# Geometric self-attention, cross-attention and capacity-limited expert layer with normalisation

A Trainium2 kernel in raw Bass, and a series of changes to it. Each change is traced through the code, then its result is given.

A batch loop of eight trips runs self-attention with a line-geometry bias, cross-attention, normalisation and routing, with one program per engine. PE results pass through eight PSUM banks split into three rings, and `d_ready`/`d_done`, `a_ready`/`a_done` and `o_ready`/`o_done` count their filling and emptying. Pool computes inverse square roots and scatters token rows to expert slots in DRAM, and a second loop runs 32 experts, four per trip. A last loop of eight trips gathers four expert rows per token, adds the shared part, normalises and stores. DVE orders its own dependent instructions through `vec_step` and `fin_step`, waiting after each instruction that `step` or `fin` marks.

## The inputs

The reference program's inputs, by name, type and shape:

~~~text
x: float32 [8, 256, 256]
ctx_768: float32 [8, 256, 192]
L0_attn_Wqkv: float32 [768, 256]
L0_attn_bqkv: float32 [768]
L0_attn_W1w: float32 [64, 256]
L0_attn_W2w: float32 [64, 256]
L0_attn_W1r: float32 [64, 256]
L0_attn_W2r: float32 [64, 256]
L0_attn_bias_scale: float32 [16]
L0_attn_Wout: float32 [256, 256]
L0_attn_bout: float32 [256]
L0_xattn_w_q: float32 [256, 1024]
L0_xattn_w_kv: float32 [192, 2048]
L0_xattn_w_out: float32 [1024, 256]
L0_xattn_b_out: float32 [256]
L0_ffn_gate_w: float32 [32, 256]
L0_ffn_w_gate_up: float32 [32, 256, 256]
L0_ffn_w_down: float32 [32, 128, 256]
L0_ffn_shared_w_gate_up: float32 [256, 256]
L0_ffn_shared_w_down: float32 [128, 256]
~~~

## The kernel

This version passes the check below. Parts that the changes do not touch are left out, as marked.

~~~python
from contextlib import ExitStack
import numpy as np
import concourse.bass as bass
from concourse import mybir
F32 = mybir.dt.float32
BF16 = mybir.dt.bfloat16
U32 = mybir.dt.uint32
ALU = mybir.AluOpType
ACT = mybir.ActivationFunctionType
X = mybir.AxisListType.X
P = 128
B, T, D = 8, 256, 256
TT = T // P
H, DH = 16, 16
XH, XD = 16, 64
C = 192
CP = C // 2
E, K, CAP, I = 32, 4, 256, 128
N = B * T
SLOTS = E * CAP
EPS = 1e-5
NEG = -1e30
RD, RA, RO = 3, 3, 2
GROUPS = H // 4
LOOK = 2
RING = 4
VEC_STEPS = 34
# ... lines 28 to 58 left out
def build(nc, x, xT, ctxT, wall, bias, wout, wq, wkv, wo, gate, wgu, wdn, shgu, shdn, const, out):
    dn, an, on = plan()
    UD, UA, UO = len(dn), len(an), len(on)
    ctx = ExitStack()
    with ctx:
        def sb(name, shape, dt=F32):
            return ctx.enter_context(nc.sbuf_tensor(name, shape, dt))
        def sem(name):
            return ctx.enter_context(nc.semaphore(name))
        bank = [ctx.enter_context(nc.psum_tensor(f"bank{i}", [P, 512], F32)) for i in range(8)]
        slots = nc.dram_tensor("slots", [SLOTS + N * K, D], F32, kind="Internal").ap()
        expert_rows = nc.dram_tensor("expert_rows", [SLOTS, D], F32, kind="Internal").ap()
        def d_bank(*u):
            return bank[dn[u] % RD]
        def a_bank(*u):
            return bank[RD + an[u] % RA]
        def o_bank(*u):
            return bank[RD + RA + on[u] % RO]
# ... lines 77 to 91 left out
        wkv_s = sb("wkv_s", [CP, 2, 2 * XH * XD])
        wo_s = sb("wo_s", [P, 8, D])
        gate_s = sb("gate_s", [P, 2, E])
        shgu_s, shdn_s = sb("shgu_s", [P, 2, 2 * I]), sb("shdn_s", [P, D])
        powers = sb("powers", [P, 2 * TT * H])
        zero = sb("zero", [P, 1024])
        scratch, turn_p, turn_a = sb("scratch", [P, 64]), sb("turn_p", [P, 4]), sb("turn_a", [P, 4])
        xp = sb("xp", [P, 2, T + 1])
        xr = sb("xr", [P, TT, D])
        ct = sb("ct", [CP, 2, T])
        qr = sb("qr", [P, TT * H, 32])
        ka = sb("ka", [P, TT * H, 32])
        kb = sb("kb", [P, TT * H, 32])
# ... lines 105 to 164 left out
        rows_s, gates_s = sb("rows_s", [P, 2, K], U32), sb("gates_s", [P, 2, K])
        acc, yo = y1, oh
        st3, mv3, va3, rv3 = sb("st3", [P, 2, 6]), sb("mv3", [P, 2, 2]), sb("va3", [P, 2]), sb("rv3", [P, 2])
        loaded, zeroed = sem("loaded"), sem("zeroed")
        prepared, pooled = sem("prepared"), sem("pooled")
        xt_loaded, xr_loaded, ctx_loaded = sem("xt_loaded"), sem("xr_loaded"), sem("ctx_loaded")
        xt_used, ctx_used = sem("xt_used"), sem("ctx_used")
        d_ready, d_done = sem("d_ready"), sem("d_done")
        a_ready, a_done = sem("a_ready"), sem("a_done")
        o_ready, o_done = sem("o_ready"), sem("o_done")
        vec_step = sem("vec_step")
        norms_asked, norms_done = sem("norms_asked"), sem("norms_done")
        outer_done, heads_ready = sem("outer_done"), sem("heads_ready")
        probs_ready = sem("probs_ready")
        x1_ready, rowmax_ready = sem("x1_ready"), sem("rowmax_ready")
        x2_ready, top_ready, ew_ready, chosen_ready = (sem("x2_ready"), sem("top_ready"), sem("ew_ready"),
                                                       sem("chosen_ready"))
        sge_ready, sgh_ready = sem("sge_ready"), sem("sgh_ready")
        slots_known, scattered = sem("slots_known"), sem("scattered")
        routed = sem("routed")
        ex_loaded = [sem(f"ex_loaded{s}") for s in range(4)]
# ... lines 186 to 193 left out
        LOADS = 12
        block = ctx.enter_context(nc.Block())
        @block.sync
        def _(sp):
            for dst, src in (
                (cst[:, :], const),
                (wall_s[:, :, :], wall.rearrange("(k p) n -> p k n", p=P)),
                (bias_s[:, :], bias),
                (wkv_s[:, :, :], wkv.rearrange("(k p) n -> p k n", p=CP)),
                (wout_s[:, :, :], wout.rearrange("(k p) n -> p k n", p=P)),
                (wq_s[:, :, :], wq.rearrange("(k p) n -> p k n", p=P)),
                (wo_s[:, :, :], wo.rearrange("(k p) n -> p k n", p=P)),
                (gate_s[:, :, :], gate.rearrange("(k p) n -> p k n", p=P)),
                (shgu_s[:, :, :], shgu.rearrange("(k p) n -> p k n", p=P)),
                (shdn_s[:, :], shdn),
            ):
                sp.dma_start(dst, src).then_inc(loaded, 16)
            sp.wait_ge(prepared, 1)
            rows = 1024 // D
            for c in range(SLOTS // (P * rows)):
                sp.dma_start(slots[c * P * rows:(c + 1) * P * rows, :].rearrange("(p r) n -> p (r n)", p=P),
                             zero[:, :]).then_inc(zeroed, 16)
            with sp.Fori(0, B) as b:
                sp.wait_ge(xt_used, b)
                sp.dma_start(xp[:, :, 1:T + 1], xT[bass.ds(b, 1), :, :].rearrange("o (k p) t -> p (o k) t", p=P)
                             ).then_inc(xt_loaded, 16)
                sp.wait_ge(ctx_used, b)
                sp.dma_start(ct[:, :, :], ctxT[bass.ds(b, 1), :, :].rearrange("o (k p) t -> p (o k) t", p=CP)
                             ).then_inc(ctx_loaded, 16)
                sp.wait_ge(norms_asked, 3 * b)
                sp.dma_start(xr[:, :, :], x[bass.ds(b, 1), :, :].rearrange("o (j p) n -> p (o j) n", p=P)
                             ).then_inc(xr_loaded, 16)
            def load_expert(e, s):
                sp.dma_start(we[:, s, :, :], wgu[e, :, :].rearrange("o (k p) n -> p (o k) n", p=P)
                             ).then_inc(ex_loaded[s], 16)
                sp.dma_start(wd[:, s, :], wdn[e, :, :].rearrange("o p n -> p (o n)")
                             ).then_inc(ex_loaded[s], 16)
            def load_slots(c, s):
                sp.dma_start(xe[:, s, :, :], slots[c, :].rearrange("(k p) n -> p k n", p=P)
                             ).then_inc(ex_loaded[s], 16)
            sp.wait_ge(zeroed, 16 * SLOTS * D // (P * 1024))
            for s in range(4):
                load_expert(slice(s, s + 1), s)
            sp.wait_ge(scattered, 16 * N * K // P)
            for s in range(4):
                load_slots(slice(s * CAP, (s + 1) * CAP), s)
            with sp.Fori(1, E // 4) as i:
                for s in range(4):
                    sp.wait_ge(ye_ready, 4 * i + (s - 3))
                    load_expert(bass.ds(4 * i + s, 1), s)
                    load_slots(bass.ds((4 * i + s) * CAP, CAP), s)
            with sp.Fori(0, N // P // 2) as i:
                for s in range(2):
                    sp.wait_ge(yo_ready, 2 * i + (s + 1))
                    sp.dma_start(out[bass.ds((2 * i + s) * P, P), :], yo[:, s, :]).then_inc(stored[s], 16)
            for s in range(2):
                sp.wait_ge(stored[s], 16 * N // P // 2)
        @block.tensor
        def _(pe):
            pe.wait_ge(loaded, 16 * 10)
            pe.wait_ge(prepared, 12)
            with pe.Fori(0, B) as b:
                ud, ua, uo = pe.snap(b * UD), pe.snap(b * UA), pe.snap(b * UO)
                b16 = pe.snap(b * 16)
                def d_free(*u):
                    pe.wait_ge(d_done, ud + (dn[u] + 1))
                def a_free(*u):
                    pe.wait_ge(a_done, ua + (an[u] + 1))
                def o_free(*u):
                    pe.wait_ge(o_done, uo + (on[u] + 1))
                pe.wait_ge(xt_loaded, 16 * b + 16)
                for j in range(TT):
# ... lines 266 to 306 left out
                for w, src in enumerate((qr, ka, kb)):
                    for j in range(TT):
# ... lines 309 to 313 left out
                        mm.then_inc(a_ready, 1)
                pe.wait_ge(a_done, ua + (an["t", 2, TT - 1] + 1 + RA))
                def scores(h):
                    g, r = h // 4, 32 * (h % 4)
# ... lines 318 to 332 left out
                def turn(h):
                    pe.wait_ge(probs_ready, b16 + (h + 1))
                    d_free("pt", h)
                    for c in range(3):
                        mm = pe.transpose(d_bank("pt", h)[:, c * P:(c + 1) * P],
                                          pr[:, h % RING, c * P:(c + 1) * P], ident)
                    mm.then_inc(d_ready, 1)
                def values(h):
                    pe.wait_ge(d_done, ud + (dn["pt", h] + 1 + RD))
                    if h % 8 == 0:
                        o_free("o", h // 8)
                    for j in range(TT):
                        o = o_bank("o", h // 8)[:, j * P + (h % 8) * DH:j * P + (h % 8 + 1) * DH]
                        for i in range(j + 1):
                            mm = pe.matmul(o, pt[:, h % RING, (j + i) * P:(j + i + 1) * P],
                                           v[:, i, h * DH:(h + 1) * DH], start=(i == 0), stop=(i == j))
                    if h % 8 == 7:
                        mm.then_inc(o_ready, 1)
                for h in range(-LOOK, H + 1):
                    if h + LOOK < H:
                        scores(h + LOOK)
                    if 0 <= h < H:
                        turn(h)
                    if h >= 1:
                        values(h - 1)
                pe.wait_ge(o_done, uo + (on["o", 1] + 1 + RO))
                a_free("ot")
                for j in range(TT):
                    for k in range(2):
                        mm = pe.transpose(a_bank("ot")[:, k * T + j * P:k * T + (j + 1) * P],
                                          oh[:, j, k * P:(k + 1) * P], ident)
                mm.then_inc(a_ready, 1)
                pe.wait_ge(a_done, ua + (an["ot",] + 1 + RA))
                d_free("out")
                for j in range(TT):
# ... lines 368 to 370 left out
                mm.then_inc(d_ready, 1)
                pe.wait_ge(x1_ready, 2 * b + 2)
                d_free("x1t")
                for j in range(TT):
# ... lines 375 to 387 left out
                def scores2(h):
                    r, c = XD * (h % 2), h // 2
                    if c % 2 == 0 and h % 2 == 0:
                        pe.wait_ge(a_done, ua + (an["q", h // 4] + 1 + RA))
                    a_free("s", h)
                    for j in range(TT):
                        mm = pe.matmul(a_bank("s", h)[:, j * T:(j + 1) * T], qt[r:r + XD, c, j * P:(j + 1) * P],
                                       kt2[r:r + XD, c, :], start=True, stop=True)
                    mm.then_inc(a_ready, 1)
                def turn2(h):
                    pe.wait_ge(a_done, ua + (an["s", h] + 1 + RA))
                    d_free("pt2", h)
                    for j in range(TT):
                        for i in range(TT):
                            mm = pe.transpose(d_bank("pt2", h)[:, i * T + j * P:i * T + (j + 1) * P],
                                              pr[:, h % RING, j * T + i * P:j * T + (i + 1) * P], ident)
                    mm.then_inc(d_ready, 1)
                def values2(h):
                    pe.wait_ge(d_done, ud + (dn["pt2", h] + 1 + RD))
                    if h % 4 == 0:
                        o_free("o2", h // 4)
                    for j in range(TT):
                        o = o_bank("o2", h // 4)[:, j * T + (h % 4) * XD:j * T + (h % 4 + 1) * XD]
                        for i in range(TT):
                            mm = pe.matmul(o, pt[:, h % RING, i * T + j * P:i * T + (j + 1) * P],
                                           v2[:, i, h * XD:(h + 1) * XD], start=(i == 0), stop=(i == 1))
                    if h % 4 == 3:
                        mm.then_inc(o_ready, 1)
                for h in range(-LOOK, XH + 1):
                    if h + LOOK < XH:
                        scores2(h + LOOK)
                    if 0 <= h < XH:
                        turn2(h)
                    if h >= 1:
                        values2(h - 1)
                for n in range(4):
                    pe.wait_ge(o_done, uo + (on["o2", n] + 1 + RO))
                    a_free("o2t", n)
                    for c in range(2):
                        for j in range(TT):
                            mm = pe.transpose(a_bank("o2t", n)[:, c * T + j * P:c * T + (j + 1) * P],
                                              o2[:, j, (2 * n + c) * P:(2 * n + c + 1) * P], ident)
                    mm.then_inc(a_ready, 1)
                pe.wait_ge(a_done, ua + (an["o2t", 3] + 1 + RA))
                d_free("out2")
                for j in range(TT):
# ... lines 434 to 472 left out
            pe.wait_ge(d_done, B * UD + RD)
            pe.wait_ge(a_done, B * UA + RA)
            pe.wait_ge(o_done, B * UO + RO)
            with pe.Fori(0, E // 4) as i:
                i4, i48 = pe.snap(4 * i), pe.snap(48 * i)
                def turn_slots(s):
                    pe.wait_ge(ex_loaded[s], i48 + 48)
                    pe.wait_ge(xet_done, i4 + max(s - 1, 0))
                    for k in range(2):
                        for c in range(2):
                            mm = pe.transpose(bank[s % 2][:, k * CAP + c * P:k * CAP + (c + 1) * P],
                                              xe[:, s, c, k * P:(k + 1) * P], ident)
                    mm.then_inc(xet_ready, 1)
                def gate_up(s):
                    pe.wait_ge(xet_done, i4 + (s + 1))
                    pe.wait_ge(he_ready, i4 + max(s - 1, 0))
                    for c in range(2):
                        for k in range(2):
                            mm = pe.matmul(bank[2 + s % 2][:, c * CAP:(c + 1) * CAP],
                                           we[:, s, k, c * I:(c + 1) * I], xet[:, s, k, :],
                                           start=(k == 0), stop=(k == 1))
                    mm.then_inc(gu_ready, 1)
                def down(s):
                    pe.wait_ge(he_ready, i4 + (s + 1))
                    pe.wait_ge(ye_done, i4 + max(s - 1, 0))
                    for c in range(2):
                        mm = pe.matmul(bank[4 + s % 2][:, c * D:(c + 1) * D], he[:, s, c * P:(c + 1) * P],
                                       wd[:, s, :], start=True, stop=True)
                    mm.then_inc(ye_ready, 1)
# ... lines 502 to 506 left out
                    if s >= 2:
                        down(s - 2)
        @block.scalar
        def _(act):
            act.wait_ge(prepared, 12)
            for r in range(RA):
                nc.scalar.copy(turn_a[:, r:r + 1], ident[:, 0:1]).then_inc(a_done, 1)
            with act.Fori(0, B) as b:
                ua, ud = act.snap(b * UA), act.snap(b * UD)
                b16 = act.snap(b * 16)
                def ready(*u):
                    act.wait_ge(a_ready, ua + (an[u] + 1))
                for n in range(4):
                    ready("k", n)
                    nc.scalar.copy(kt2[:, 2 * n:2 * n + 2, :].rearrange("p c t -> p (c t)"), a_bank("k", n)[:, :]
                                   ).then_inc(a_done, 1)
                for n in range(4):
                    ready("v", n)
                    nc.scalar.copy(v2[:, n // 2, n % 2 * 512:(n % 2 + 1) * 512], a_bank("v", n)[:, :]
                                   ).then_inc(a_done, 1)
                for w in range(3):
                    for j in range(TT):
                        dst = qrt[:, :, :] if w == 0 else kt[:, w - 1, :, :]
                        ready("t", w, j)
                        nc.scalar.copy(dst[:, :, j * P:(j + 1) * P],
                                       a_bank("t", w, j)[:, :].rearrange("p (g t) -> p g t", g=GROUPS)
                                       ).then_inc(a_done, 1)
                def absolute(h):
                    ready("y", h)
                    nc.scalar.activation(ab[:, h % RING, :], a_bank("y", h)[:, 0:384], ACT.Abs
                                         ).then_inc(a_done, 1)
                def exps(h):
                    act.wait_ge(d_done, ud + (dn["x", h] + 1 + RD))
                    for j in range(TT):
                        cols = slice(0, P) if j == 0 else slice(P, 3 * P)
                        ins = nc.scalar.activation(pr[:, h % RING, cols], nl[:, h % RING, cols], ACT.Exp,
                                                   bias=nm[:, h % RING, j:j + 1], scale=-1.0,
                                                   accum_out=rs[:, j, h:h + 1])
                    ins.then_inc(probs_ready, 1)
# ... lines 546 to 551 left out
                nc.scalar.copy(oht[:, :, :].rearrange("p k t -> p (k t)"), a_bank("ot")[:, :]
                               ).then_inc(a_done, 1)
                for n in range(4):
                    ready("q", n)
                    nc.scalar.copy(qt[:, 2 * n:2 * n + 2, :].rearrange("p c t -> p (c t)"), a_bank("q", n)[:, :]
                                   ).then_inc(a_done, 1)
                for h in range(XH):
                    act.wait_ge(rowmax_ready, b16 + (h + 1))
                    for j in range(TT):
                        ins = nc.scalar.activation(pr[:, h % RING, j * T:(j + 1) * T],
                                                   a_bank("s", h)[:, j * T:(j + 1) * T], ACT.Exp,
                                                   bias=nm2[:, h % RING, j:j + 1], scale=1.0,
                                                   accum_out=rs2[:, j, h:h + 1])
                    ins.then_inc(a_done, 1)
                for n in range(4):
                    ready("o2t", n)
                    nc.scalar.copy(o2t[:, 2 * n:2 * n + 2, :].rearrange("p c t -> p (c t)"),
                                   a_bank("o2t", n)[:, :]).then_inc(a_done, 1)
                ready("sg", 0)
                nc.scalar.activation(sge[:, :], a_bank("sg", 0)[:, 0:T], ACT.Exp, scale=-1.0
                                     ).then_inc(sge_ready, 1)
                nc.scalar.copy(sgg[:, :], a_bank("sg", 0)[:, 0:T]).then_inc(a_done, 1)
                ready("sg", 1)
                nc.scalar.copy(sgu[:, :], a_bank("sg", 1)[:, 0:T]).then_inc(a_done, 1)
                act.wait_ge(top_ready, b + 1)
                for j in range(TT):
                    ins = nc.scalar.activation(ew[:, j, :], m8[:, j, 0:K], ACT.Exp, bias=nmx[:, j:j + 1],
                                               scale=1.0, accum_out=ws[:, j:j + 1])
                ins.then_inc(ew_ready, 1)
                for n in range(UA - 1 - an["sg", 1]):
                    nc.scalar.copy(turn_a[:, n:n + 1], ident[:, 0:1]).then_inc(a_done, 1)
            with act.Fori(0, E // 4) as i:
                i4, i64 = act.snap(4 * i), act.snap(64 * i)
                def silu(s):
                    act.wait_ge(gu_ready, i4 + (s + 1))
                    nc.scalar.activation(sl[:, s, :], bank[2 + s % 2][:, 0:CAP], ACT.Silu).then_inc(sl_ready, 1)
                def rows_out(s):
                    if s == 0:
                        act.wait_ge(ye_stored, i64)
                    act.wait_ge(ye_ready, i4 + (s + 1))
                    nc.scalar.copy(ye[:, s, :, :].rearrange("p c n -> p (c n)"), bank[4 + s % 2][:, :]
                                   ).then_inc(ye_done, 1)
                    act.wait_ge(ye_done, i4 + (s + 1))
                    act.dma_start(expert_rows[bass.ds((4 * i + s) * CAP, CAP), :].rearrange("(c p) n -> p c n", p=P),
                                  ye[:, s, :, :]).then_inc(ye_stored, 16)
# ... lines 597 to 602 left out
        def _(pool):
            pool.memset(powers[:, :], -0.5).then_inc(pooled, 1)
            pool.wait_ge(pooled, 1)
            pool.wait_ge(zeroed, 16 * SLOTS * D // (P * 1024))
            with pool.Fori(0, B) as b:
                def power(n, dst, src, cols):
                    pool.wait_ge(norms_asked, 3 * b + (n + 1))
                    pool.tensor_tensor(dst, src, powers[:, 0:cols], ALU.pow).then_inc(norms_done, 1)
                power(0, rn[:, :], ss[:, :], 2 * TT * H)
                power(1, rv[:, :], va[:, :], TT)
                power(2, rv[:, :], va[:, :], TT)
                pool.wait_ge(slots_known, b + 1)
                pool.tensor_tensor(turn_p[:, 0:1], powers[:, 0:1], powers[:, 0:1], ALU.mult)
                for j in range(TT):
                    for k in range(K):
                        c = j * K + k
                        pool.indirect_dma_start(
                            out=slots[:, :], out_offset=bass.IndirectOffsetOnAxis(ap=slot_i[:, c:c + 1], axis=0),
                            in_=x2[:, j, :], in_offset=None).then_inc(scattered, 16)
            pool.wait_ge(ye_stored, 16 * E)
            with pool.Fori(0, N // P // 2) as i:
                for s in range(2):
                    pool.wait_ge(picks_ready, 2 * i + (s + 1))
                    pool.tensor_tensor(turn_p[:, 1 + s:2 + s], powers[:, 0:1], powers[:, 0:1], ALU.mult)
                    for k in range(K):
                        pool.indirect_dma_start(
                            out=gr[:, s, k, :], out_offset=None, in_=expert_rows[:, :],
                            in_offset=bass.IndirectOffsetOnAxis(ap=rows_s[:, s, k:k + 1], axis=0),
                        ).then_inc(gathered[s], 16)
                for s in range(2):
                    pool.wait_ge(var_ready, 2 * i + (s + 1))
                    pool.tensor_tensor(rv3[:, s:s + 1], va3[:, s:s + 1], powers[:, 0:1], ALU.pow
                                       ).then_inc(rstd_ready, 1)
        @block.vector
        def _(dve):
            steps = [0]
            def after(ins, sem_, at):
                ins.then_inc(sem_, 1)
                dve.wait_ge(sem_, at)
            nc.vector.memset(zero[:, :], 0.0).then_inc(prepared, 1)
            for t in (qr, ka, kb):
                nc.vector.memset(t[:, :, :], 0.0)
            nc.vector.memset(xp[:, :, 0:1], 0.0).then_inc(vec_step, 1)
            nc.vector.memset(before[:, :], 0.0).then_inc(vec_step, 1)
            nc.vector.memset(ones[:, :], 1.0).then_inc(prepared, 1)
            nc.vector.memset(ones_b[:, :], 1.0).then_inc(prepared, 1)
            dve.wait_ge(loaded, 16 * 10)
            nc.vector.tensor_copy(ident_b[:, :], ident).then_inc(prepared, 1)
            nc.vector.tensor_tensor(before_b[:, :], tri, ident, ALU.subtract).then_inc(prepared, 1)
            nc.vector.tensor_copy(spare[:, :], spare0).then_inc(prepared, 1)
            nc.vector.tensor_scalar(sgn[:, :], bscale, 0.0, 2.0, ALU.is_ge, ALU.mult).then_inc(prepared, 1)
            dve.wait_ge(prepared, 7)
            after(nc.vector.tensor_scalar(sgn[:, :], sgn[:, :], -1.0, None, ALU.add), prepared, 8)
            nc.vector.tensor_scalar(nsgn[:, :], sgn[:, :], -1.0, None, ALU.mult)
            nc.vector.tensor_tensor(absb[:, :], bscale, sgn[:, :], ALU.mult)
            sg3 = sgn[:, :].unsqueeze(2).to_broadcast([P, H, DH])
            for w in (wall_s[:, 0, 0:D], wall_s[:, 1, 0:D], bqkv[:, 0:D]):
                w3 = w.rearrange("p (h d) -> p h d", d=DH)
                ins = nc.vector.scalar_tensor_tensor(out=w3, in0=w3, scalar=float(DH) ** -0.5, in1=sg3,
                                                     op0=ALU.mult, op1=ALU.mult)
            ins.then_inc(prepared, 1)
            nc.vector.tensor_scalar(wq_s[:, :, :], wq_s[:, :, :], float(XD) ** -0.5, None, ALU.mult
                                    ).then_inc(prepared, 1)
            for h in range(H):
                ins = nc.vector.tensor_scalar(mask_s[:, h, :], mask, sgn[:, h:h + 1], None, ALU.mult)
            ins.then_inc(prepared, 1)
            nc.vector.memset(nm[:, :, :], 0.0).then_inc(prepared, 1)
            dve.wait_ge(prepared, 12)
            for r in range(RD):
                nc.vector.memset(scratch[:, 3 + r:4 + r], 0.0).then_inc(d_done, 1)
            for r in range(RO):
                nc.vector.memset(scratch[:, 6 + r:7 + r], 0.0).then_inc(o_done, 1)
            with dve.Fori(0, B) as b:
                ud, ua, uo = dve.snap(b * UD), dve.snap(b * UA), dve.snap(b * UO)
                vs = dve.snap(b * VEC_STEPS)
                steps[0] = 2
                def step(ins, carry=False):
                    steps[0] += 1
                    ins.then_inc(vec_step, 1)
                    dve.wait_ge(vec_step, vs + steps[0])
                    if carry:
                        nc.vector.memset(scratch[:, 11:12], 0.0)
                def ready(*u):
                    dve.wait_ge(d_ready, ud + (dn[u] + 1))
                def tt(o, a, c, op):
                    return nc.vector.tensor_tensor(o, a, c, op)
                for j in range(TT):
                    hs = slice(j * H, (j + 1) * H)
# ... lines 691 to 702 left out
                def points(c):
                    return lw[:, c, :].rearrange("p (h i) -> p h i", i=4)
                wide = [P, TT * H, 4, 4]
                for w, (p1, p2) in enumerate(((3, 0), (1, 2))):
                    tt(pp[:, w, :, :, :], points(p1).unsqueeze(3).to_broadcast(wide),
                       points(p2).unsqueeze(2).to_broadcast(wide), ALU.mult)
                    if w:
                        step(nc.vector.memset(scratch[:, 12:13], 0.0))
                for c, (i, k) in enumerate(((2, 3), (3, 1), (1, 2), (0, 3), (2, 0), (0, 1))):
                    tt(ll[:, 0, :, c:c + 1], pp[:, 0, :, i, k:k + 1], pp[:, 0, :, k, i:i + 1], ALU.subtract)
                for c, i, n in ((0, 0, 3), (3, 1, 2), (5, 2, 1)):
                    ins = tt(ll[:, 1, :, c:c + n], pp[:, 1, :, i, i + 1:i + 1 + n],
                             pp[:, 1, :, i + 1:i + 1 + n, i], ALU.subtract)
                step(ins)
                lf = ll[:, :, :, :].rearrange("p w h c -> p (w h) c")
                step(tt(sq[:, :, :], lf, lf, ALU.mult))
                step(nc.vector.tensor_reduce(ss[:, :], sq[:, :, :], X, ALU.add))
                nc.vector.tensor_scalar(ss[:, :], ss[:, :], 1e-24, None, ALU.max).then_inc(norms_asked, 1)
                dve.wait_ge(norms_done, 3 * b + 1)
                half = TT * H
# ... lines 723 to 726 left out
                for j in range(TT):
                    jw = kb[:, j * H:(j + 1) * H, DH:DH + 6]
                    tt(oo[:, j, :].rearrange("p (h a c) -> p h a c", a=6, c=6),
                       jw.unsqueeze(3).to_broadcast([P, H, 6, 6]), jw.unsqueeze(2).to_broadcast([P, H, 6, 6]),
                       ALU.mult).then_inc(outer_done, 1)
                for j in range(TT):
                    for f in range(2):
# ... lines 734 to 742 left out
                for j in range(TT):
                    hs = slice(j * H, (j + 1) * H)
                    ins = tt(qr[:, hs, DH:DH + 6], rm[:, hs, :], absb[:, :].unsqueeze(2).to_broadcast([P, H, 6]),
                             ALU.mult)
                ins.then_inc(heads_ready, 1)
                def logits(h):
                    ready("x", h)
                    dve.wait_ge(a_done, ua + (an["y", h] + 1 + RA))
                    nc.vector.memset(scratch[:, 32 + h:33 + h], 0.0)
                    for j in range(TT):
                        cols = slice(0, P) if j == 0 else slice(P, 3 * P)
                        ins = nc.vector.tensor_tensor_reduce(
                            out=nl[:, h % RING, cols], in0=ab[:, h % RING, cols], in1=d_bank("x", h)[:, cols],
                            scale=nsgn[:, h:h + 1], scalar=3e38, op0=ALU.add, op1=ALU.min,
                            accum_out=nm[:, h % RING, j:j + 1])
                    ins.then_inc(d_done, 1)
# ... lines 759 to 766 left out
                for f in range(2):
                    dve.wait_ge(o_ready, uo + (on["o", f] + 1))
                    ins = tt(oh[:, :, f * P:(f + 1) * P].rearrange("p j (h d) -> p j h d", d=DH),
                             o_bank("o", f)[:, 0:256].rearrange("p (j h d) -> p j h d", j=TT, d=DH),
                             ri[:, :, f * 8:(f + 1) * 8].unsqueeze(3).to_broadcast([P, TT, 8, DH]), ALU.mult)
                    ins.then_inc(o_done, 1)
                def norm(src, dst, asked, ready_sem):
                    for j in range(TT):
                        ins = nc.vector.bn_stats(st[:, j, :], src[:, j, :])
                    step(ins, carry=True)
                    for j in range(TT):
                        ins = nc.vector.bn_aggr(mv[:, j, :], st[:, j, :])
                    step(ins)
                    nc.vector.tensor_scalar(va[:, :], mv[:, :, 1], EPS, None, ALU.add).then_inc(norms_asked, 1)
                    dve.wait_ge(norms_done, 3 * b + (asked + 1))
                    for j in range(TT):
                        nc.vector.tensor_scalar(dst[:, j, :], src[:, j, :], mv[:, j, 0:1], rv[:, j:j + 1],
                                                ALU.subtract, ALU.mult).then_inc(ready_sem, 1)
                flat = "p j n -> p (j n)"
                ready("out")
                dve.wait_ge(xr_loaded, 16 * b + 16)
                ins = tt(y1[:, :, :].rearrange(flat), d_bank("out")[:, :], xr[:, :, :].rearrange(flat), ALU.add)
                ins.then_inc(d_done, 1)
                dve.wait_ge(d_done, ud + (dn["out",] + 1 + RD))
                step(tt(y1[:, :, :], y1[:, :, :], bout.unsqueeze(1).to_broadcast([P, TT, D]), ALU.add))
                norm(y1, x1, 1, x1_ready)
                ready("x1t")
                nc.vector.tensor_copy(x1t[:, :, :].rearrange("p k t -> p (k t)"), d_bank("x1t")[:, :]
                                      ).then_inc(d_done, 1)
                def rowmax(h):
                    dve.wait_ge(a_ready, ua + (an["s", h] + 1))
                    nc.vector.tensor_reduce(nm2[:, h % RING, :], a_bank("s", h)[:, :].rearrange(
                        "p (j t) -> p j t", j=TT), X, ALU.max, negate=True).then_inc(rowmax_ready, 1)
                def outputs2(n):
                    hs = slice(4 * n, 4 * n + 4)
                    step(nc.vector.reciprocal(ri2[:, :, hs], rs2[:, :, hs]))
                    dve.wait_ge(o_ready, uo + (on["o2", n] + 1))
                    tt(o2[:, :, n * T:(n + 1) * T].rearrange("p j (h d) -> p j h d", d=XD),
                       o_bank("o2", n)[:, :].rearrange("p (j h d) -> p j h d", j=TT, d=XD),
                       ri2[:, :, hs].unsqueeze(3).to_broadcast([P, TT, 4, XD]), ALU.mult).then_inc(o_done, 1)
                for h in range(-LOOK, XH):
                    if h + LOOK < XH:
                        rowmax(h + LOOK)
                    if h >= 0:
                        ready("pt2", h)
                        nc.vector.tensor_copy(pt[:, h % RING, :], d_bank("pt2", h)[:, :]).then_inc(d_done, 1)
                    if h >= 4 and h % 4 == 1:
# ... lines 814 to 822 left out
                ready("x2t")
                nc.vector.tensor_copy(x2t[:, :, :].rearrange("p k t -> p (k t)"), d_bank("x2t")[:, :]
                                      ).then_inc(d_done, 1)
                ready("lg")
                nc.vector.tensor_copy(lg[:, :, :].rearrange("p j e -> p (j e)"), d_bank("lg")[:, 0:TT * E]
                                      ).then_inc(d_done, 1)
                dve.wait_ge(d_done, ud + (dn["lg",] + 1 + RD))
                nc.vector.memset(scratch[:, 17:18], 0.0)
                for j in range(TT):
                    ins = nc.vector.max(m8[:, j, :], lg[:, j, :])
                step(ins)
                nc.vector.tensor_scalar(nmx[:, :], m8[:, :, 0], -1.0, None, ALU.mult).then_inc(top_ready, 1)
                for j in range(TT):
                    ins = nc.vector.max_index(i8[:, j, :], m8[:, j, :], lg[:, j, :])
# ... lines 837 to 847 left out
                step(nc.vector.reciprocal(sgr[:, :], sge[:, :]))
                dve.wait_ge(a_done, ua + (an["sg", 1] + 1 + RA))
                step(tt(sgr[:, :], sgr[:, :], sgg[:, :], ALU.mult))
                tt(sgh[:, :], sgr[:, :], sgu[:, :], ALU.mult).then_inc(sgh_ready, 1)
                ready("sh")
                tt(base_all[:, bass.ds(b, 1), :, :].rearrange("p o j n -> p (o j n)"), d_bank("sh")[:, :],
# ... lines 854 to 882 left out
                for n in range(UD - 1 - dn["pos",]):
                    nc.vector.memset(scratch[:, 3 + n:4 + n], 0.0).then_inc(d_done, 1)
                assert steps[0] - 2 == VEC_STEPS, steps
            with dve.Fori(0, E // 4) as i:
                i4 = dve.snap(4 * i)
                def slots_turned(s):
                    dve.wait_ge(xet_ready, i4 + (s + 1))
                    nc.vector.tensor_copy(xet[:, s, :, :].rearrange("p k t -> p (k t)"), bank[s % 2][:, :]
                                          ).then_inc(xet_done, 1)
                def hidden(s):
                    dve.wait_ge(sl_ready, i4 + (s + 1))
                    tt(he[:, s, :], bank[2 + s % 2][:, CAP:2 * CAP], sl[:, s, :], ALU.mult).then_inc(he_ready, 1)
                slots_turned(0)
                for s in range(4):
                    if s < 3:
                        slots_turned(s + 1)
                    hidden(s)
            with dve.Fori(0, N // P // 2) as i:
                i2, i64 = dve.snap(2 * i), dve.snap(64 * i)
                FS = 12
                fs = dve.snap(FS * i)
                steps[0] = 0
                def fin(ins, carry=False):
                    steps[0] += 1
                    ins.then_inc(fin_step, 1)
                    dve.wait_ge(fin_step, fs + steps[0])
                    if carry:
                        nc.vector.memset(scratch[:, 18:19], 0.0)
                for s in range(2):
                    nc.vector.tensor_copy(gates_s[:, s, :],
                                          gates_all[:, bass.ds(i, 1), s * K:(s + 1) * K].rearrange("p o c -> p (o c)"))
                    nc.vector.tensor_copy(rows_s[:, s, :],
                                          rows_all[:, bass.ds(i, 1), s * K:(s + 1) * K].rearrange("p o c -> p (o c)")
                                          ).then_inc(picks_ready, 1)
                for s in range(2):
                    dve.wait_ge(gathered[s], i64 + 64)
                    prev = base_all[:, bass.ds(i, 1), s, :].rearrange("p o n -> p (o n)")
                    for k in range(K):
                        fin(nc.vector.scalar_tensor_tensor(out=acc[:, s, :], in0=gr[:, s, k, :],
                                                           scalar=gates_s[:, s, k:k + 1], in1=prev,
                                                           op0=ALU.mult, op1=ALU.add))
                        prev = acc[:, s, :]
                    fin(nc.vector.bn_stats(st3[:, s, :], acc[:, s, :]), carry=True)
                    fin(nc.vector.bn_aggr(mv3[:, s, :], st3[:, s, :]))
                    nc.vector.tensor_scalar(va3[:, s:s + 1], mv3[:, s, 1:2], EPS, None, ALU.add
                                            ).then_inc(var_ready, 1)
                for s in range(2):
                    dve.wait_ge(rstd_ready, i2 + (s + 1))
                    dve.wait_ge(stored[s], 16 * i)
                    nc.vector.tensor_scalar(yo[:, s, :], acc[:, s, :], mv3[:, s, 0:1], rv3[:, s:s + 1],
                                            ALU.subtract, ALU.mult).then_inc(yo_ready, 1)
                assert steps[0] == FS, steps
def kernel(**a):
    import concourse.bacc as _bacc
    from concourse.bass_utils import run_bass_kernel_spmd as _run
    a = {k: np.asarray(v) for k, v in a.items()}
    def rows(v):
        return np.broadcast_to(v.reshape(1, -1), (P, v.size))
    r = np.arange(P)
    spare = SLOTS + (np.arange(TT)[None, :, None] * P + r[:, None, None]) * K + np.arange(K)
    const = np.concatenate([
        np.eye(P), r[:, None] <= r[None, :], np.where(r[None, :] > r[:, None], NEG, 0.0),
        np.broadcast_to(np.arange(E), (P, E)), spare.reshape(P, TT * K)], axis=1).astype(np.float32)
    x = a["x"]
    arrays = {
        "x": x,
        "xT": x.transpose(0, 2, 1),
        "ctxT": a["ctx_768"].transpose(0, 2, 1),
        "wall": np.concatenate([a["L0_attn_Wqkv"], a["L0_attn_W2w"], a["L0_attn_W1r"], a["L0_attn_W2r"],
                                a["L0_attn_W1w"]], axis=0).T,
        "bias": np.concatenate([rows(a["L0_attn_bqkv"]), rows(a["L0_attn_bout"]), rows(a["L0_xattn_b_out"]),
                                rows(a["L0_attn_bias_scale"])], axis=1),
        "wout": a["L0_attn_Wout"].T,
        "wq": a["L0_xattn_w_q"],
        "wkv": a["L0_xattn_w_kv"],
        "wo": a["L0_xattn_w_out"],
        "gate": a["L0_ffn_gate_w"].T,
        "wgu": a["L0_ffn_w_gate_up"],
        "wdn": a["L0_ffn_w_down"],
        "shgu": a["L0_ffn_shared_w_gate_up"],
        "shdn": a["L0_ffn_shared_w_down"],
        "const": const,
    }
    nc = _bacc.Bacc("TRN2", target_bir_lowering=False, num_devices=1)
    args = []
    for name, v in arrays.items():
        arrays[name] = v = np.ascontiguousarray(v)
        args.append(nc.dram_tensor(name, v.shape, mybir.dt.from_np(v.dtype), kind="ExternalInput").ap())
    args.append(nc.dram_tensor("out", (N, D), F32, kind="ExternalOutput").ap())
    build(nc, *args)
    got = _run(nc, [arrays], core_ids=[0])
    return got.results[0]["out"].reshape(B, T, D)
~~~

## The check

Each version is built for the chip and then run in the instruction-level simulator with its race detector on. The run must end, and the outputs must be finite and agree with the reference within bounds. A version can fail by a data race (a PSUM bank conflict among them), a semaphore race, a deadlock, NaN or inf, wrong values, a read of memory that it has not written, or a refusal by the build. The simulator fills memory that was never written with NaN and refuses most reads of bytes that still belong to an earlier tile.

## Change 1, to the kernel above

~~~diff
--- before.py
+++ after.py
@@ -681,7 +681,7 @@
                     ins.then_inc(vec_step, 1)
                     dve.wait_ge(vec_step, vs + steps[0])
                     if carry:
-                        nc.vector.memset(scratch[:, 11:12], 0.0)
+                        nc.vector.memset(scratch[:, 2:3], 0.0)
                 def ready(*u):
                     dve.wait_ge(d_ready, ud + (dn[u] + 1))
                 def tt(o, a, c, op):
@@ -707,7 +707,7 @@
                     tt(pp[:, w, :, :, :], points(p1).unsqueeze(3).to_broadcast(wide),
                        points(p2).unsqueeze(2).to_broadcast(wide), ALU.mult)
                     if w:
-                        step(nc.vector.memset(scratch[:, 12:13], 0.0))
+                        step(nc.vector.memset(scratch[:, 0:1], 0.0))
                 for c, (i, k) in enumerate(((2, 3), (3, 1), (1, 2), (0, 3), (2, 0), (0, 1))):
                     tt(ll[:, 0, :, c:c + 1], pp[:, 0, :, i, k:k + 1], pp[:, 0, :, k, i:i + 1], ALU.subtract)
                 for c, i, n in ((0, 0, 3), (3, 1, 2), (5, 2, 1)):
~~~

The change moves the DVE filler memset behind `carry` from `scratch` column 11 to column 2, and the stepped memset after the `pp` products from column 12 to column 0. Two things are to be checked: whether columns 0 and 2 of `scratch` are free of unordered accesses by any other engine, and whether `bn_stats` is still ordered before `bn_aggr` and `pp` before the subtractions.

The vector block's other printed writes to `scratch` take columns `3 + r`, `6 + r`, 17, 18, `32 + h` and `3 + n`, so they start at 3. The scalar fillers go to `turn_a` and the Pool multiplies to `turn_p`. In the printed lines columns 0 and 2 thus have only their DVE writer. Column 0's memset passes through `step`, which waits for that memset's own count. Column 2's memset is followed in `norm` by `bn_aggr`, and `step(ins)` waits for the last of these. The Trainium skill's PSUM page calls the VectorE queue strict FIFO, so that wait also covers the memset before the column is written again.

The last `bn_stats` carries `ins.then_inc(vec_step, 1)`, and `dve.wait_ge(vec_step, vs + steps[0])` stands before the memset and `bn_aggr`. The `pp` products precede the column 0 memset in the queue, and its wait stands before the subtractions. `steps[0]` starts at 2, matching two increments before the loop, and the number of `step` calls is unchanged. Both orders come from `vec_step`, which the column does not touch.

Verdict: it passes the check.

Result: the version passed the check.

## Change 2, to the kernel above

~~~diff
--- before.py
+++ after.py
@@ -510,7 +510,7 @@
         def _(act):
             act.wait_ge(prepared, 12)
             for r in range(RA):
-                nc.scalar.copy(turn_a[:, r:r + 1], ident[:, 0:1]).then_inc(a_done, 1)
+                nc.scalar.copy(scratch[:, r:r + 1], ident[:, 0:1]).then_inc(a_done, 1)
             with act.Fori(0, B) as b:
                 ua, ud = act.snap(b * UA), act.snap(b * UD)
                 b16 = act.snap(b * 16)
@@ -579,7 +579,7 @@
                                                scale=1.0, accum_out=ws[:, j:j + 1])
                 ins.then_inc(ew_ready, 1)
                 for n in range(UA - 1 - an["sg", 1]):
-                    nc.scalar.copy(turn_a[:, n:n + 1], ident[:, 0:1]).then_inc(a_done, 1)
+                    nc.scalar.copy(scratch[:, n:n + 1], ident[:, 0:1]).then_inc(a_done, 1)
             with act.Fori(0, E // 4) as i:
                 i4, i64 = act.snap(4 * i), act.snap(64 * i)
                 def silu(s):
~~~

The change points the scalar engine's filler copies, before and at the end of the batch loop, at columns of `scratch` instead of `turn_a`. Two things are to be checked: whether the columns written for `r` and for `n` up to `UA - 1 - an["sg", 1]` stay disjoint from every `scratch` column the vector engine writes, and whether `a_done` still gets the same increments at the same points.

Before the loop `r` runs over `RA` = 3 values, so the scalar engine writes columns 0 to 2. At the end, `a_bank` picks `bank[RD + an[u] % RA]` without `b`, so an iteration must fill whole rounds of three units; completing a round takes at most two copies, so without further padding `n` is at most 1. The printed vector writes to `scratch` are `3 + r`, `6 + r`, 11, 12, 17, 18, `32 + h` and `3 + n`, all from column 3 upward. The two engines' columns do not meet, and 64 columns hold both.

Each copy still reads `ident[:, 0:1]` and still ends in `.then_inc(a_done, 1)`, with the same trips. The three initial counts and any tail counts therefore arrive where they did. PE's `pe.wait_ge(a_done, ua + (an["t", 2, TT - 1] + 1 + RA))` includes those three fillers and, through `ua`, any tail copies of earlier trips, and the scalar engine's later `ready("y", h)` depends on PE passing it, so any tail copy follows the completed earlier copies of its column.

Verdict: it passes the check.

Result: the version passed the check.

## Change 3, to the kernel above

~~~diff
--- before.py
+++ after.py
@@ -95,7 +95,7 @@
         shgu_s, shdn_s = sb("shgu_s", [P, 2, 2 * I]), sb("shdn_s", [P, D])
         powers = sb("powers", [P, 2 * TT * H])
         zero = sb("zero", [P, 1024])
-        scratch, turn_p, turn_a = sb("scratch", [P, 64]), sb("turn_p", [P, 4]), sb("turn_a", [P, 4])
+        scratch, turn_p, turn_a = sb("scratch", [P, 64]), sb("turn_p", [P, 1]), sb("turn_a", [P, 4])
         xp = sb("xp", [P, 2, T + 1])
         xr = sb("xr", [P, TT, D])
         ct = sb("ct", [CP, 2, T])
@@ -168,7 +168,7 @@
         loaded, zeroed = sem("loaded"), sem("zeroed")
         prepared, pooled = sem("prepared"), sem("pooled")
         xt_loaded, xr_loaded, ctx_loaded = sem("xt_loaded"), sem("xr_loaded"), sem("ctx_loaded")
-        xt_used, ctx_used = sem("xt_used"), sem("ctx_used")
+        xt_used, xr_used, ctx_used = sem("xt_used"), sem("xr_used"), sem("ctx_used")
         d_ready, d_done = sem("d_ready"), sem("d_done")
         a_ready, a_done = sem("a_ready"), sem("a_done")
         o_ready, o_done = sem("o_ready"), sem("o_done")
@@ -176,7 +176,8 @@
         norms_asked, norms_done = sem("norms_asked"), sem("norms_done")
         outer_done, heads_ready = sem("outer_done"), sem("heads_ready")
         probs_ready = sem("probs_ready")
-        x1_ready, rowmax_ready = sem("x1_ready"), sem("rowmax_ready")
+        oh_ready, x1_ready, rowmax_ready, o2_ready = (sem("oh_ready"), sem("x1_ready"), sem("rowmax_ready"),
+                                                      sem("o2_ready"))
         x2_ready, top_ready, ew_ready, chosen_ready = (sem("x2_ready"), sem("top_ready"), sem("ew_ready"),
                                                        sem("chosen_ready"))
         sge_ready, sgh_ready = sem("sge_ready"), sem("sgh_ready")
@@ -220,7 +221,7 @@
                 sp.wait_ge(ctx_used, b)
                 sp.dma_start(ct[:, :, :], ctxT[bass.ds(b, 1), :, :].rearrange("o (k p) t -> p (o k) t", p=CP)
                              ).then_inc(ctx_loaded, 16)
-                sp.wait_ge(norms_asked, 3 * b)
+                sp.wait_ge(xr_used, b)
                 sp.dma_start(xr[:, :, :], x[bass.ds(b, 1), :, :].rearrange("o (j p) n -> p (o j) n", p=P)
                              ).then_inc(xr_loaded, 16)
             def load_expert(e, s):
@@ -355,7 +356,7 @@
                         turn(h)
                     if h >= 1:
                         values(h - 1)
-                pe.wait_ge(o_done, uo + (on["o", 1] + 1 + RO))
+                pe.wait_ge(oh_ready, 2 * b + 2)
                 a_free("ot")
                 for j in range(TT):
                     for k in range(2):
@@ -421,7 +422,7 @@
                     if h >= 1:
                         values2(h - 1)
                 for n in range(4):
-                    pe.wait_ge(o_done, uo + (on["o2", n] + 1 + RO))
+                    pe.wait_ge(o2_ready, 4 * b + (n + 1))
                     a_free("o2t", n)
                     for c in range(2):
                         for j in range(TT):
@@ -612,7 +613,7 @@
                 power(1, rv[:, :], va[:, :], TT)
                 power(2, rv[:, :], va[:, :], TT)
                 pool.wait_ge(slots_known, b + 1)
-                pool.tensor_tensor(turn_p[:, 0:1], powers[:, 0:1], powers[:, 0:1], ALU.mult)
+                pool.tensor_tensor(turn_p[:, :], powers[:, 0:1], powers[:, 0:1], ALU.mult)
                 for j in range(TT):
                     for k in range(K):
                         c = j * K + k
@@ -623,7 +624,7 @@
             with pool.Fori(0, N // P // 2) as i:
                 for s in range(2):
                     pool.wait_ge(picks_ready, 2 * i + (s + 1))
-                    pool.tensor_tensor(turn_p[:, 1 + s:2 + s], powers[:, 0:1], powers[:, 0:1], ALU.mult)
+                    pool.tensor_tensor(turn_p[:, :], powers[:, 0:1], powers[:, 0:1], ALU.mult)
                     for k in range(K):
                         pool.indirect_dma_start(
                             out=gr[:, s, k, :], out_offset=None, in_=expert_rows[:, :],
@@ -770,6 +771,7 @@
                              o_bank("o", f)[:, 0:256].rearrange("p (j h d) -> p j h d", j=TT, d=DH),
                              ri[:, :, f * 8:(f + 1) * 8].unsqueeze(3).to_broadcast([P, TT, 8, DH]), ALU.mult)
                     ins.then_inc(o_done, 1)
+                    nc.vector.memset(scratch[:, 14:15], 0.0).then_inc(oh_ready, 1)
                 def norm(src, dst, asked, ready_sem):
                     for j in range(TT):
                         ins = nc.vector.bn_stats(st[:, j, :], src[:, j, :])
@@ -787,6 +789,7 @@
                 dve.wait_ge(xr_loaded, 16 * b + 16)
                 ins = tt(y1[:, :, :].rearrange(flat), d_bank("out")[:, :], xr[:, :, :].rearrange(flat), ALU.add)
                 ins.then_inc(d_done, 1)
+                nc.vector.memset(scratch[:, 15:16], 0.0).then_inc(xr_used, 1)
                 dve.wait_ge(d_done, ud + (dn["out",] + 1 + RD))
                 step(tt(y1[:, :, :], y1[:, :, :], bout.unsqueeze(1).to_broadcast([P, TT, D]), ALU.add))
                 norm(y1, x1, 1, x1_ready)
@@ -804,6 +807,7 @@
                     tt(o2[:, :, n * T:(n + 1) * T].rearrange("p j (h d) -> p j h d", d=XD),
                        o_bank("o2", n)[:, :].rearrange("p (j h d) -> p j h d", j=TT, d=XD),
                        ri2[:, :, hs].unsqueeze(3).to_broadcast([P, TT, 4, XD]), ALU.mult).then_inc(o_done, 1)
+                    nc.vector.memset(scratch[:, 16:17], 0.0).then_inc(o2_ready, 1)
                 for h in range(-LOOK, XH):
                     if h + LOOK < XH:
                         rowmax(h + LOOK)
@@ -899,7 +903,7 @@
                     hidden(s)
             with dve.Fori(0, N // P // 2) as i:
                 i2, i64 = dve.snap(2 * i), dve.snap(64 * i)
-                FS = 12
+                FS = 16
                 fs = dve.snap(FS * i)
                 steps[0] = 0
                 def fin(ins, carry=False):
@@ -931,6 +935,8 @@
                     dve.wait_ge(stored[s], 16 * i)
                     nc.vector.tensor_scalar(yo[:, s, :], acc[:, s, :], mv3[:, s, 0:1], rv3[:, s:s + 1],
                                             ALU.subtract, ALU.mult).then_inc(yo_ready, 1)
+                for s in range(4):
+                    fin(nc.vector.memset(scratch[:, s:s + 1], 0.0))
                 assert steps[0] == FS, steps
 def kernel(**a):
     import concourse.bacc as _bacc
~~~

The change shrinks `turn_p` to one shared column, signals `oh_ready`, `xr_used` and `o2_ready` from new memsets that replace three older waits, and adds four stepped memsets per final iteration. Two things are to be checked: whether each signalling memset completes only after the preceding `tt` has finished with `oh`, `xr` or `o2`, and whether every wait value, including `FS`, matches the increments per iteration.

Each signalling memset is queued directly behind its `tt` on DVE's strict FIFO, and its increment fires on its own completion. The counts agree: two `oh_ready` per iteration against `2 * b + 2`, one `xr_used` against `b`, one `o2_ready` per `outputs2(n)` against `4 * b + (n + 1)`, and 2 × 6 + 4 = 16 `fin` calls against `FS = 16`.

The memset of `scratch[:, 14:15]` stands inside `for f in range(2)`, so an iteration writes column 14 twice. Between the writes DVE waits only on `o_ready`, raised by PE after `values(15)`. PE waits on `oh_ready` only for `2 * b + 2`, after both; DVE never waits on it; the `o_done` of `f` = 0 belongs to the `tt` ahead of the memset. No semaphore orders the second write behind the first: a data race on `scratch`. Both store 0.0, so a chip would hold the same bytes.

The shared `turn_p` column has the same fault between `s` = 0 and 1, but that loop follows `pool.wait_ge(ye_stored, 16 * E)`, long after the batch loop's first trip.

Verdict: it fails with a data race.

Result: the version failed with a data race.

~~~text
RaceCondition: Single-core race (core 0)
WRITE(scratch) without proper synchronization with prior op WRITE(scratch) which is DVE instruction #174, but this WRITE is only synchronized with DVE instructions through #172.
Prior Instruction I-2237 : DVE Memset out=[dt.float32@scratch_set+14:[[64, 128], [1, 1]]] mode=Const constant=0  update:S[oh_ready]++1
Current Instruction I-2242 : DVE Memset out=[dt.float32@scratch_set+14:[[64, 128], [1, 1]]] mode=Const constant=0  update:S[oh_ready]++1
~~~

## Change 4, on top of change 2

~~~diff
--- before.py
+++ after.py
@@ -611,8 +611,8 @@
                 power(0, rn[:, :], ss[:, :], 2 * TT * H)
                 power(1, rv[:, :], va[:, :], TT)
                 power(2, rv[:, :], va[:, :], TT)
+                pool.wait_ge(pooled, 1)
                 pool.wait_ge(slots_known, b + 1)
-                pool.tensor_tensor(turn_p[:, 0:1], powers[:, 0:1], powers[:, 0:1], ALU.mult)
                 for j in range(TT):
                     for k in range(K):
                         c = j * K + k
@@ -622,8 +622,8 @@
             pool.wait_ge(ye_stored, 16 * E)
             with pool.Fori(0, N // P // 2) as i:
                 for s in range(2):
+                    pool.wait_ge(pooled, 1)
                     pool.wait_ge(picks_ready, 2 * i + (s + 1))
-                    pool.tensor_tensor(turn_p[:, 1 + s:2 + s], powers[:, 0:1], powers[:, 0:1], ALU.mult)
                     for k in range(K):
                         pool.indirect_dma_start(
                             out=gr[:, s, k, :], out_offset=None, in_=expert_rows[:, :],
~~~

The change removes both Pool multiplies into `turn_p` ahead of the indirect DMAs and adds a constant wait on `pooled` before the `slots_known` and `picks_ready` waits. Two things are to be checked: whether `pooled` is at 1 whenever either loop waits on it, and whether the register-valued `slots_known` and `picks_ready` waits can stand directly before `indirect_dma_start` and order its reads of `slot_i`, `x2` and `rows_s`.

`pool.memset(powers[:, :], -0.5).then_inc(pooled, 1)` raises `pooled` to 1, and Pool passes `pool.wait_ge(pooled, 1)` before either loop begins. The added waits ask for that same count in all eight trips of each loop, so Pool has already seen it met.

In the version it starts from, the multiplies read `powers`, write `turn_p` and increment nothing; the DMAs use neither tensor. The waits `slots_known` at `b + 1` and `picks_ready` at `2 * i + (s + 1)` keep their values and now face the DMAs directly. The Trainium skill's DMA page says that a semaphore wait happens on the issuing sequencer before dispatch; `act.wait_ge(ye_done, i4 + (s + 1))` already stands so before `act.dma_start`. The scatters therefore read `slot_i` and `x2` behind the same count. Each `rows_s[:, s, :]` copy raises `picks_ready` once, two per trip, so a gather starts after its copy. DVE rewrites that slot only after `gathered[s]` reaches `i64 + 64`, four DMAs of 16.

Verdict: it passes the check.

Result: the version passed the check.

## Change 5, to the kernel above

~~~diff
--- before.py
+++ after.py
@@ -707,7 +707,7 @@
                     tt(pp[:, w, :, :, :], points(p1).unsqueeze(3).to_broadcast(wide),
                        points(p2).unsqueeze(2).to_broadcast(wide), ALU.mult)
                     if w:
-                        step(nc.vector.memset(scratch[:, 12:13], 0.0))
+                        step(nc.vector.memset(scratch[:, 0:1], 0.0))
                 for c, (i, k) in enumerate(((2, 3), (3, 1), (1, 2), (0, 3), (2, 0), (0, 1))):
                     tt(ll[:, 0, :, c:c + 1], pp[:, 0, :, i, k:k + 1], pp[:, 0, :, k, i:i + 1], ALU.subtract)
                 for c, i, n in ((0, 0, 3), (3, 1, 2), (5, 2, 1)):
@@ -746,9 +746,9 @@
                              ALU.mult)
                 ins.then_inc(heads_ready, 1)
                 def logits(h):
+                    dve.wait_ge(prepared, 12)
                     ready("x", h)
                     dve.wait_ge(a_done, ua + (an["y", h] + 1 + RA))
-                    nc.vector.memset(scratch[:, 32 + h:33 + h], 0.0)
                     for j in range(TT):
                         cols = slice(0, P) if j == 0 else slice(P, 3 * P)
                         ins = nc.vector.tensor_tensor_reduce(
~~~

The change moves one stepped memset to `scratch` column 0 and, in `logits`, replaces the memset before the reductions with an earlier constant wait on `prepared`. Two things are to be checked: whether the register-valued `d_ready` and `a_done` waits can stand directly before `tensor_tensor_reduce` and hold it until `ab` and its bank are written, and whether `scratch` column 0 has no unordered writer elsewhere.

In `logits`, `ready("x", h)` waits on `d_ready` for the bank, and the `a_done` wait asks for `ua + (an["y", h] + 1 + RA)`. The three fillers give `RA`, and `absolute(h)` adds the unit's own 1 when `ab[:, h % RING, :]` is written. Both waits precede `tensor_tensor_reduce` in DVE's queue, and an engine instruction starts only when its semaphore condition is met; `rowmax` already sets a register-valued wait directly before `tensor_reduce`. The deleted memset incremented nothing and shared no operand with the reduction. `prepared` gets 12 increments, and DVE passed `dve.wait_ge(prepared, 12)` before the loop, so the constant wait is already met. That wait also covers `nsgn`, written earlier in the same FIFO.

Column 0 is written by one memset per iteration, inside `step`, which waits for that memset's `vec_step` count before DVE goes on. The other printed vector writes use column 3 and up, and the scalar fillers use `turn_a`. Successive writes of column 0 are ordered by that wait.

Verdict: it passes the check.

Result: the version passed the check.

## Change 6, to the kernel above

~~~diff
--- before.py
+++ after.py
@@ -899,15 +899,15 @@
                     hidden(s)
             with dve.Fori(0, N // P // 2) as i:
                 i2, i64 = dve.snap(2 * i), dve.snap(64 * i)
-                FS = 12
+                FS = 16
                 fs = dve.snap(FS * i)
                 steps[0] = 0
-                def fin(ins, carry=False):
+                def fin(ins, fixed=False):
                     steps[0] += 1
                     ins.then_inc(fin_step, 1)
+                    if fixed:
+                        dve.wait_ge(prepared, 12)
                     dve.wait_ge(fin_step, fs + steps[0])
-                    if carry:
-                        nc.vector.memset(scratch[:, 18:19], 0.0)
                 for s in range(2):
                     nc.vector.tensor_copy(gates_s[:, s, :],
                                           gates_all[:, bass.ds(i, 1), s * K:(s + 1) * K].rearrange("p o c -> p (o c)"))
@@ -922,7 +922,7 @@
                                                            scalar=gates_s[:, s, k:k + 1], in1=prev,
                                                            op0=ALU.mult, op1=ALU.add))
                         prev = acc[:, s, :]
-                    fin(nc.vector.bn_stats(st3[:, s, :], acc[:, s, :]), carry=True)
+                    fin(nc.vector.bn_stats(st3[:, s, :], acc[:, s, :]), fixed=True)
                     fin(nc.vector.bn_aggr(mv3[:, s, :], st3[:, s, :]))
                     nc.vector.tensor_scalar(va3[:, s:s + 1], mv3[:, s, 1:2], EPS, None, ALU.add
                                             ).then_inc(var_ready, 1)
@@ -931,6 +931,8 @@
                     dve.wait_ge(stored[s], 16 * i)
                     nc.vector.tensor_scalar(yo[:, s, :], acc[:, s, :], mv3[:, s, 0:1], rv3[:, s:s + 1],
                                             ALU.subtract, ALU.mult).then_inc(yo_ready, 1)
+                for s in range(4):
+                    fin(nc.vector.memset(scratch[:, s:s + 1], 0.0))
                 assert steps[0] == FS, steps
 def kernel(**a):
     import concourse.bacc as _bacc
~~~

The change drops the memset between `bn_stats` and `bn_aggr` in the final loop, puts a constant `prepared` wait before that `fin_step` wait, and adds four stepped memsets per iteration. Two things are to be checked: whether the `fin` calls per iteration number exactly `FS`, and whether the register-valued `fin_step` wait can stand directly before `bn_aggr` and hold it until `st3` is written.

For each of two values of `s`, the loop calls `fin` four times for `scalar_tensor_tensor`, once for `bn_stats` and once for `bn_aggr`. That is 12, and the four memsets make 16, equal to `FS = 16`; `fs` is `FS * i`, so trip `i` starts from exactly `16 * i` increments. Each memset waits for its own count, which orders columns 0 to 3 between trips. Any earlier write of column 3, by `3 + r` or `3 + n`, lies before this loop, with at least 12 waits on later DVE counts in between.

`bn_stats` carries `ins.then_inc(fin_step, 1)`, which fires on its completion. With `fixed=True` DVE then passes `prepared` at 12, already reached before the batch loop, and waits for `fs + steps[0]`, the count that only this `bn_stats` completes. `bn_aggr` is next in the queue and cannot start before that, so `st3[:, s, :]` is written. The fourth `scalar_tensor_tensor` already has the same register-valued wait directly before `bn_stats`. The deleted memset touched column 18 and incremented nothing.

Verdict: it passes the check.

Result: the version passed the check.

## Change 7, on top of change 6

~~~diff
--- before.py
+++ after.py
@@ -826,8 +826,8 @@
                 ready("lg")
                 nc.vector.tensor_copy(lg[:, :, :].rearrange("p j e -> p (j e)"), d_bank("lg")[:, 0:TT * E]
                                       ).then_inc(d_done, 1)
+                dve.wait_ge(prepared, 12)
                 dve.wait_ge(d_done, ud + (dn["lg",] + 1 + RD))
-                nc.vector.memset(scratch[:, 17:18], 0.0)
                 for j in range(TT):
                     ins = nc.vector.max(m8[:, j, :], lg[:, j, :])
                 step(ins)
~~~

The change removes the memset of `scratch` column 17 between the `d_done` wait for `lg` and the first `nc.vector.max`, and adds a constant wait on `prepared` before that `d_done` wait. Two things are to be checked: whether the register-valued `d_done` wait can stand directly before `nc.vector.max` and hold it until `lg` is written, and whether `prepared` is at 12 in every iteration of the batch loop.

The `lg` copy ends in `.then_inc(d_done, 1)`. Counting `RD` = 3 fillers, `ud` from earlier iterations, `dn["lg",]` earlier units and its own 1, it brings `d_done` to `ud + (dn["lg",] + 1 + RD)`, the value that the wait asks for. `nc.vector.max` is the next engine instruction behind that wait. The Trainium skill's VectorE page says that a same-engine read after write needs protection and that a semaphore gives it; the wait does so without an instruction in between. A register-valued wait already stands directly before `tensor_reduce` in `rowmax`. The deleted memset wrote only column 17 and raised no semaphore, so no count shifts.

Before the loop `prepared` is raised by `zero`, `ones`, `ones_b`, `ident_b`, `before_b`, `spare`, two writes of `sgn`, the scaled weights, `wq_s`, `mask_s` and `nm`: 12 in all. DVE passes `dve.wait_ge(prepared, 12)` before `dve.Fori(0, B)`, so the same constant is already met in each of the eight iterations and cannot block.

Verdict: it passes the check.

Result: the version passed the check.
